# A change to a kernel

A Trainium2 kernel in raw Bass. Each change is traced through the code before it is run; then its result is given, and at the end why.

## The inputs

From the reference program:

~~~python
kernel_name = 'mk_seq_preln_d1_jaxref_r4_8a8dcb'
~~~

The reference program's inputs, by name, type and shape:

~~~text
L0_attn_x: float32 [4, 1024, 512]
L0_attn_Wq: float32 [512, 512]
L0_attn_bq: float32 [512]
L0_attn_Wk: float32 [512, 512]
L0_attn_bk: float32 [512]
L0_attn_Wv: float32 [512, 512]
L0_attn_bv: float32 [512]
L0_attn_Wo: float32 [512, 512]
L0_attn_bo: float32 [512]
L0_ffn_gate_up_packed: int32 [2816, 64]
L0_ffn_gate_up_scales: float16 [4, 2816]
L0_ffn_down_packed: int32 [512, 176]
L0_ffn_down_scales: float16 [11, 512]
~~~

## The kernel

This version passes the check below. Parts that the changes do not touch are left out, as marked.

~~~python
from contextlib import ExitStack
import numpy as np
import concourse.bass as bass
from concourse import mybir
P = 128
BATCH, SEQ, F = 4, 1024, 512
HEADS, HD = 8, 64
PAIRS = HEADS // 2
KT = F // P
ST = SEQ // P
NC = 512
FFN = 1408
FI = FFN // P
GROUPS = F // P
NIB = 8
LN_EPS, RMS_EPS = 1e-5, 1e-6
SCORE_SCALE = HEADS ** -0.5
UNITS = PAIRS * ST * 2
PV_UNITS = 4
# ... lines 20 to 25 stand in the diff
class Ring:
    def __init__(self, uses, banks):
        self.number = {u: n for n, u in enumerate(uses)}
        self.bank = {u: n % banks for n, u in enumerate(uses)}
        self.turn = {u: n // banks for n, u in enumerate(uses)}
        self.total = len(uses)
# ... lines 32 to 39 stand in the diff
    for p in range(PAIRS):
        for n, u in enumerate((1, 5, 9, 12) if 0 < p < PAIRS - 1 else (5, 8, 10, 13)):
# ... lines 42 to 48 stand in the diff
def build(nc, x, Wq, bq, Wk, bk, Wv, bv, Wo, bo, gu_packed, gu_scales, d_packed, d_scales, out):
    f32, f32r, i32, f16 = mybir.dt.float32, mybir.dt.float32r, mybir.dt.int32, mybir.dt.float16
    ctx = ExitStack()
# ... lines 52 to 57 stand in the diff
        minus_half = ctx.enter_context(nc.sbuf_tensor("minus_half", [P, 4], f32))
        consts_of = {
# ... lines 60 to 62 left out
            "bq": consts[:, P + 64:P + 64 + PAIRS],
# ... lines 64 to 71 stand in the diff
    ALU, ACT = mybir.AluOpType, mybir.ActivationFunctionType
    GW, DW = F // NIB, FFN // NIB
# ... lines 74 to 78 left out
    TILES = [("gu", t) for t in range(2 * FI)] + [("down", i) for i in range(FI)]
    BANKS = 8
    ring = Ring(TILES, BANKS)
    ctx = ExitStack()
    with ctx:
        sb = lambda name, shape, dt: ctx.enter_context(nc.sbuf_tensor(name, shape, dt))
        sem = lambda name: ctx.enter_context(nc.semaphore(name))
# ... lines 86 to 96 left out
        psum = ctx.enter_context(nc.psum_tensor("prep_psum", [P, BANKS, NC], f32))
# ... lines 98 to 219 left out
        def _(pe):
# ... lines 221 to 226 left out
            for n, (kind, t) in enumerate(TILES):
# ... lines 228 to 231 left out
                if ring.turn[kind, t]:
                    pe.wait_ge(tile_staged[ring.bank[kind, t]], ring.turn[kind, t])
                for q in range(4):
                    at = t * F + q * P if kind == "gu" else 2 * FI * F + q * FFN + t * P
# ... lines 236 to 249 stand in the diff
    PROBS = 4
    ctx = ExitStack()
    with ctx:
        sb = lambda name, shape, dt=f32: ctx.enter_context(nc.sbuf_tensor(name, shape, dt))
        sem = lambda name: ctx.enter_context(nc.semaphore(name))
        wq, wk, wv, wo = (sb(n, [P, KT, F]) for n in ("wq", "wk", "wv", "wo"))
        bv_rows, bo_rows = sb("bv_rows", [P, F]), sb("bo_rows", [P, F])
        x_in = sb("x_in", [P, 2, F])
        stats = sb("stats", [P, 2, 6])
        mean_var = sb("mean_var", [P, 2, 2])
        var_eps = sb("var_eps", [P, 2, 1])
        rstd = sb("rstd", [P, 2, 1])
        shift = sb("shift", [P, 2, 1])
        xn = sb("xn", [P, 2, F])
# ... lines 264 to 273 left out
        probs = sb("probs", [P, PROBS, SEQ])
        probsT = sb("probsT", [P, 2, ST, 2, PV_TOKENS])
        recip_cols = sb("recip_cols", [P, 2, PV_TOKENS])
# ... lines 277 to 282 stand in the diff
        wqk_loaded, wv_loaded, wo_loaded = sem("wqk_loaded"), sem("wv_loaded"), sem("wo_loaded")
        x_loaded = [sem(f"x_loaded{n}") for n in range(2)]
# ... lines 285 to 290 stand in the diff
        rstd_ready = sem("rstd_ready")
        shift_ready = sem("shift_ready")
        norm_done = sem("norm_done")
# ... lines 294 to 304 left out
        general_done = sem("general_done")
        emptied = [sem(f"general_emptied{n}") for n in range(2)]
        block = ctx.enter_context(nc.Block(name="attention"))
        def done(use, b=None):
            if b is None:
                return first.number[use] + 1
            return b * body.total + (first.total + body.number[use] + 1)
        def empty(use, b=None):
            if b is None:
                return first.turn[use] + 1
            return b * body.turns[0] + (first.turns[0] + body.turn[use] + 1)
# ... lines 316 to 327 left out
        def _(sp):
            def load_x(i, source, free):
# ... lines 330 to 335 stand in the diff
            sp.dma_start(wk[:], Wk.rearrange("(t p) n -> p t n", p=P)).then_inc(wqk_loaded, 16)
            for i in range(2, ST):
                load_x(i, x_tiles[i], i - 1)
            sp.dma_start(wv[:], Wv.rearrange("(t p) n -> p t n", p=P)).then_inc(wv_loaded, 16)
# ... lines 340 to 343 left out
            with sp.Fori(0, BATCH) as b:
# ... lines 345 to 348 left out
                for i in range(ST):
                    use = ("wo", i)
                    sp.wait_ge(emptied[body.bank[use]], empty(use, b))
                    sp.dma_start(tile_at(x1_scratch, b * ST + i), x1_out[:, i % 2, :]).then_inc(stored[i % 2], 16)
# ... lines 353 to 360 stand in the diff
            def inverse_std(i, count):
                pool.wait_ge(var_ready, count)
                nc.gpsimd.tensor_tensor(rstd[:, i % 2, :], var_eps[:, i % 2, :], minus_half[:, 0:1],
                                        ALU.pow).then_inc(rstd_ready, 1)
            def low_parts(use, count, ops_before):
# ... lines 366 to 370 left out
                for h in range(2):
                    own, other = slice(h * HD, (h + 1) * HD), slice((1 - h) * HD, (2 - h) * HD)
                    for m, rows in enumerate((other,) if n < 2 else (own, other)):
                        nc.gpsimd.tensor_tensor(low[rows, h, tok], qk_full[own, n % 2, :],
# ... lines 375 to 380 stand in the diff
                low_parts(("qk", 0, n), n + 1, low_ops(n))
            pool.wait_ge(wo_loaded, 32)
            with pool.Fori(0, BATCH) as b:
                for g in range(UNITS):
                    for i in range(ST):
                        if stats_unit(i) == g:
                            inverse_std(i, b * ST + (ST + i + 1))
                    for use in filler[g]:
# ... lines 389 to 398 stand in the diff
                kind = use[0]
                ring = first if b is None else body
                bank = ring.bank[use]
                if kind == "xt":
                    act.wait_ge(general_done, done(use, b))
                    i = use[1]
                    nc.scalar.activation(xnT[:, :, i * P:(i + 1) * P], general_psum[:, bank, :].rearrange(
                        "p (k t) -> p k t", k=KT), ACT.Copy).then_inc(emptied[bank], 1)
                if kind == "qk":
                    _, p, n = use
                    act.wait_ge(general_done, done(use, b))
                    if split is not None:
                        act.wait_ge(low_ready, split)
                    bias, scale = (bq_scaled[:, p:p + 1], SCORE_SCALE) if n < 2 else (consts_of["bk"](p), 1.0)
                    nc.scalar.activation(qk_full[:, n % 2, :], general_psum[:, bank, :], ACT.Identity, bias=bias,
                                         scale=scale).then_inc(emptied[bank], 1)
                if kind == "pv":
                    c = use[1]
                    act.wait_ge(general_done, done(use, b))
                    nc.scalar.activation(recip_cols[:, c % 2, :], general_psum[:, bank, PV_TOKENS:],
                                         ACT.Copy).then_inc(cols_ready, 1)
            def copy_transposed(g, b):
                _, st, h = unit(g)
                c = g // PV_UNITS
                act.wait_ge(transposed, b * (2 * UNITS) + (2 * PROBS + 2 * g + 1))
# ... lines 424 to 429 stand in the diff
                copy_out(("xt", i))
            for n in range(4):
                copy_out(("qk", 0, n), None, low_ops(n - 1) if n >= 2 else None)
            with act.Fori(0, BATCH) as b:
                for g in range(UNITS + LAG):
                    short = g >= UNITS or not filler[g]
                    if g >= LAG and short:
# ... lines 437 to 442 stand in the diff
                                             accum_out=sums[:, g // PV_UNITS % 2, g % PV_UNITS:g % PV_UNITS + 1],
                                             ).then_inc(exp_done, 1)
                        for use in filler[g]:
                            copy_out(use, b, b * low_ops(QK_ROW) + low_ops(3 + qk_order[use])
                                     if use[0] == "qk" else None)
# ... lines 448 to 453 stand in the diff
                s = i % 2
                dve.wait_ge(x_loaded[s], loads)
                nc.vector.bn_stats(stats[:, s, :], x_in[:, s, :]).then_inc(stats_step, 1)
                dve.wait_ge(stats_step, tile * 2 + 1)
                dve.sem_inc(stats_seen, 1)
                nc.vector.bn_aggr(mean_var[:, s, :], stats[:, s, :]).then_inc(stats_step, 1)
                dve.wait_ge(stats_step, tile * 2 + 2)
                nc.vector.tensor_scalar(var_eps[:, s, :], mean_var[:, s, 1:2], LN_EPS, None,
                                        ALU.add).then_inc(var_ready, 1)
            def normalise(i, tile, slot_read=None):
                s = i % 2
                dve.wait_ge(rstd_ready, tile + 1)
                nc.vector.scalar_tensor_tensor(shift[:, s, :], mean_var[:, s, 0:1], -1.0, rstd[:, s, :], ALU.mult,
                                               ALU.mult).then_inc(shift_ready, 1)
                dve.wait_ge(shift_ready, tile + 1)
                if slot_read is not None:
                    dve.wait_ge(general_done, slot_read)
                nc.vector.tensor_scalar(xn[:, s, :], x_in[:, s, :], rstd[:, s, :], shift[:, s, :], ALU.mult,
                                        ALU.add).then_inc(norm_done, 1)
            def high_parts(use, b=None):
# ... lines 474 to 478 left out
                for h in range(2):
                    own, other = slice(h * HD, (h + 1) * HD), slice((1 - h) * HD, (2 - h) * HD)
# ... lines 481 to 488 stand in the diff
                                            ALU.add).then_inc(emptied[bank], 1)
                if kind == "pv":
                    c = use[1]
                    p, tok = place(c)
                    dve.wait_ge(cols_ready, b * PV_CHUNKS + (c + 1))
                    nc.vector.tensor_tensor(featsT[:, p, tok], general_psum[:, bank, 0:PV_TOKENS],
                                            recip_cols[:, c % 2, :], ALU.mult).then_inc(emptied[bank], 1)
                if kind == "wo":
                    i = use[1]
                    dve.wait_ge(general_done, done(use, b))
                    dve.wait_ge(residual_ready, b * ST + (i + 1))
                    if i < 2:
# ... lines 501 to 508 stand in the diff
                dve.wait_ge(transposed, b * (2 * UNITS) + (2 * PROBS + 2 * g + 2))
# ... lines 510 to 519 left out
            for i in range(ST + 1):
                if i < ST:
                    tile_stats(i, 16 * (i // 2 + 1), i)
                if i:
                    normalise(i - 1, i - 1, done(("xt", i - 3)) if i >= 3 else None)
# ... lines 525 to 530 stand in the diff
                        dve.wait_ge(scores_done, b * UNITS + (g + 1))
# ... lines 532 to 549 left out
        def _(pe):
            def project(use, b=None):
# ... lines 552 to 577 left out
                elif kind == "pv":
# ... lines 579 to 589 left out
                    for m in range(PV_UNITS // 2):
# ... lines 591 to 596 stand in the diff
                        feats = ("pv", PV_CHUNKS - 1)
                        pe.wait_ge(emptied[body.bank[feats]], empty(feats, b))
                    for p in range(PAIRS):
                        last = nc.tensor.matmul(out_bank, featsT[:, p, i * P:(i + 1) * P], wo[:, p, :],
# ... lines 601 to 627 left out
            pe.wait_ge(emptied[first.bank["xt", ST - 1]], empty(("xt", ST - 1)))
            pe.wait_ge(wqk_loaded, 32)
# ... lines 630 to 635 stand in the diff
                    if g < UNITS:
# ... lines 637 to 644 left out
                for use in tail:
                    project(use, b)
# ... lines 647 to 661 stand in the diff
    first_uses, body_uses, last_uses = ffn_uses()
    first, body, last_ring = Ring(first_uses, BANKS), Ring(body_uses, BANKS), Ring(last_uses, BANKS)
    BODIES = CHUNKS - 1
    SLOTS = 3
    out_tiles = out.rearrange("b (t p) f -> (b t) p f", p=P)
    ctx = ExitStack()
    with ctx:
# ... lines 669 to 684 stand in the diff
        h = sb("h", [P, SLOTS, NC])
# ... lines 686 to 692 left out
        mean_square = sb("mean_square", [P, CT])
# ... lines 694 to 710 stand in the diff
        h_ready = sem("h_ready")
# ... lines 712 to 723 left out
        class Phase:
            def __init__(self, c, ring, chunk):
                self.c, self.ring, self.chunk = c, ring, chunk
            def bank(self, use):
                return self.ring.bank[use]
            def done(self, use):
                return self.total(body.total, first.total) + self.ring.number[use] + 1
            def turn(self, use):
                bank = self.ring.bank[use]
                return self.total(body.turns[bank], first.turns[bank]) + self.ring.turn[use]
            def total(self, per_body, before):
                if self.ring is first:
                    return 0
# ... lines 737 to 743 stand in the diff
                return self.chunk_of(use) * FI + use[1]
        def phases(eng, program):
            program(Phase(None, first, 0), first_uses)
            with eng.Fori(0, BODIES) as c:
                program(Phase(c, body, c), body_uses)
# ... lines 749 to 756 stand in the diff
        def down_slot(i, j):
            return down_part[:, i % SLOTS, {1: 0, 3: 1, 2: 2}[j], :]
        def freed(i, count):
            back = {0: FI % SLOTS, 1: FI % SLOTS, 2: FI % SLOTS + SLOTS}.get(i, SLOTS)
# ... lines 761 to 769 left out
        def _(sp):
            x1_chunks = x1_scratch.rearrange("(c r) p f -> c p r f", r=CT)
# ... lines 772 to 779 stand in the diff
                for r in range(CT):
                    sp.wait_ge(out_ready, c * CT + (r + 1))
# ... lines 782 to 798 stand in the diff
            load_residual(BODIES)
            store(BODIES)
        @block.gpsimd
        def _(pool):
            def program(ph, uses):
                for use in uses:
                    kind = use[0]
                    if kind == "gate_up":
                        _, i, n = use
                        s, which = i % SLOTS, n // GROUPS
                        if n % GROUPS == GROUPS - 1:
                            tile = ph.tile(use)
                            pool.wait_ge(emptied[ph.bank(use)], emptied_value(ph, use))
                            wait_freed(pool, (silu_ready, h_ready)[which], i, tile)
# ... lines 813 to 820 stand in the diff
                        _, i, j = use
                        if i and on_gpsimd(i, j):
                            pool.wait_ge(emptied[ph.bank(use)], emptied_value(ph, use))
# ... lines 824 to 829 left out
            def inverse_rms(chunk):
# ... lines 831 to 840 stand in the diff
            def program(ph, uses):
                for use in uses:
                    kind, bank = use[0], ph.bank(use)
                    if kind == "gate_up":
# ... lines 845 to 855 left out
                        if n == 2 * GROUPS - 1:
# ... lines 857 to 864 stand in the diff
                            target = down_slot(i, j) if i else yT[:, j, :]
                            if i > SLOTS and on_gpsimd(i - SLOTS, j):
                                act.wait_ge(y_added, added(ph, i - SLOTS, j))
                            act.wait_ge(products_done, ph.done(use))
                            nc.scalar.activation(target, psum[:, bank, :], ACT.Copy,
# ... lines 870 to 880 stand in the diff
                        if r == 0:
                            act.wait_ge(y_free, ph.chunk + 1)
                        nc.scalar.activation(y[:, r, :], psum[:, bank, :], ACT.Copy).then_inc(emptied[bank], 1)
# ... lines 884 to 890 stand in the diff
                if r or ph.ring is last_ring:
# ... lines 892 to 907 stand in the diff
            def multiply_h(i, tile):
                dve.wait_ge(silu_ready, tile + 1)
                dve.wait_ge(up_sum_ready, tile + 1)
                nc.vector.tensor_tensor(h[:, i % SLOTS, :], silu[:, i % SLOTS, :], gate_up_sum[:, i % SLOTS, 1, :],
                                        ALU.mult).then_inc(h_ready, 1)
            def low_h(i, tile):
                dve.wait_ge(h_high_ready, tile + 1)
# ... lines 915 to 934 stand in the diff
                                        ).then_inc(mean_ready, 1)
            def finish(chunk):
                dve.wait_ge(inv_rms_ready, chunk + 1)
# ... lines 938 to 941 left out
            def program(ph, uses):
                for use in uses:
                    kind, bank = use[0], ph.bank(use)
                    if kind == "gate_up":
# ... lines 946 to 948 left out
                        if n % 2:
# ... lines 950 to 952 left out
                            nc.vector.scalar_tensor_tensor(part[:, s, n // 2, :], psum[:, bank, :],
                                                           group_scale(use), part[:, s, n // 2, :], ALU.mult,
                                                           ALU.add).then_inc(emptied[bank], 1)
                        if n == GROUPS - 1 and i:
                            multiply_h(i - 1, tile - 1)
# ... lines 958 to 969 stand in the diff
                                finish(ph.chunk)
                    elif kind == "down":
# ... lines 972 to 986 left out
                        if j == KT - 1:
# ... lines 988 to 991 left out
                            if i == FI - 3:
# ... lines 993 to 1012 stand in the diff
            def program(ph, uses):
                for use in uses:
                    kind, bank = use[0], ph.bank(use)
                    if not (ph.ring is first and first.turn[use] == 0):
                        pe.wait_ge(emptied[bank], ph.turn(use))
                    if kind == "gate_up":
# ... lines 1019 to 1032 stand in the diff
                            pe.wait_ge(h_low_ready, ph.tile(use) + 1)
                        for moving in (h_high, h_low):
# ... lines 1035 to 1046 stand in the diff
                            for j in range(KT):
                                if on_gpsimd(FI - 1, j):
                                    pe.wait_ge(y_added, added(ph, FI - 1, j))
                                else:
                                    own = ("down", FI - 1, j)
                                    pe.wait_ge(emptied[ph.bank(own)], emptied_value(ph, own))
                        for j in range(KT):
# ... lines 1054 to 1059 stand in the diff
        "L0_attn_bo", "L0_ffn_gate_up_packed", "L0_ffn_gate_up_scales", "L0_ffn_down_packed", "L0_ffn_down_scales"]
def kernel(**inputs):
# ... lines 1062 to 1067 left out
    for name in _INS:
        a = _np.ascontiguousarray(inputs[name])
        arrays[f"in_{name}_dram"] = a
        args.append(nc.dram_tensor(f"in_{name}_dram", a.shape, _mybir.dt.from_np(a.dtype), kind="ExternalInput").ap())
    for i, (shape, dtype) in enumerate(_OUTS):
        dt = _mybir.dt.from_np(_np.dtype(dtype))
        args.append(nc.dram_tensor(f"out_{i}_dram", shape, dt, kind="ExternalOutput").ap())
# ... lines 1075 to 1077 left out
~~~

## The check

Each version is built for the chip and then run in the instruction-level simulator with its race detector on. The run must end, and the outputs must be finite and agree with the reference within bounds. A version can fail by a data race, a semaphore race, a deadlock, NaN or inf, wrong values, a read of memory that it has not written, or a refusal by the build. The simulator fills memory that was never written with NaN and refuses most reads of bytes that still belong to an earlier tile.

## Change 1, to the kernel above

~~~diff
--- before.py
+++ after.py
@@ -20,6 +20,7 @@
 LAG = 2
 CHUNKS = BATCH * SEQ // NC
 CT = NC // P
+EARLY_V = 2
 AHEAD = 4
 def on_gpsimd(i, j):
     return j % 2 == 1 or j == 2 and i in (3, 6)
@@ -32,8 +33,8 @@
         self.turns = [len(uses[k::banks]) for k in range(banks)]
 def attention_schedule():
     filler = {g: [] for g in range(UNITS)}
-    for g in range(4):
-        filler[g] += [("v", 2 * g), ("v", 2 * g + 1)]
+    for i in range(EARLY_V, ST):
+        filler[i - EARLY_V].append(("v", i))
     for c in range(UNITS // PV_UNITS - 1):
         filler[PV_UNITS * c + PV_UNITS + LAG + 1].append(("pv", c))
     per_pair = UNITS // PAIRS
@@ -42,7 +43,11 @@
             filler[per_pair * p + u].append(("qk", (p + 1) % PAIRS, n))
     for i in range(ST):
         filler[per_pair * (PAIRS - 1) - ST // 2 + 1 + i].insert(0, ("xt", i))
-    tail = [("pv", UNITS // PV_UNITS - 1)] + [("wo", i) for i in range(ST)]
+    tail = [("pv", UNITS // PV_UNITS - 1)]
+    for i in range(ST + 2):
+        tail.append(("wo", i) if i < ST else ("v", i - ST))
+        if i >= 2:
+            tail.append(("x1t", i - 2))
     return filler, tail
 def stats_unit(i):
     return UNITS // PAIRS * (PAIRS - 1) - ST // 2 + 1 + i - 2
@@ -52,6 +57,7 @@
     with ctx:
         ffn_values = nc.dram_tensor("ffn_values", (FI, P, 3 * F), f32, kind="Internal").ap()
         x1_scratch = nc.dram_tensor("x1_scratch", (BATCH * ST, P, F), f32, kind="Internal").ap()
+        x_parts_scratch = nc.dram_tensor("x_parts_scratch", (CHUNKS, P, 2, KT, NC), f32, kind="Internal").ap()
         ident = ctx.enter_context(nc.sbuf_tensor("ident", [P, P], f32))
         consts = ctx.enter_context(nc.sbuf_tensor("consts", [P, 2 * P], f32))
         bq_scaled = ctx.enter_context(nc.sbuf_tensor("bq_scaled", [P, PAIRS], f32))
@@ -64,8 +70,9 @@
         }
         build_prep(nc, gu_packed, gu_scales, d_packed, d_scales, bq, bk, ident, consts, consts_of, bq_scaled,
                    minus_half, ffn_values)
-        build_attention(nc, x, Wq, Wk, Wv, bv, Wo, bo, ident, consts_of, bq_scaled, minus_half, x1_scratch)
-        build_ffn(nc, x1_scratch, ffn_values, ident, consts_of, minus_half, out)
+        build_attention(nc, x, Wq, Wk, Wv, bv, Wo, bo, ident, consts_of, bq_scaled, minus_half, x1_scratch,
+                        x_parts_scratch)
+        build_ffn(nc, x1_scratch, x_parts_scratch, ffn_values, ident, consts_of, minus_half, out)
 def build_prep(nc, gu_packed, gu_scales, d_packed, d_scales, bq, bk, ident, consts, consts_of, bq_scaled,
                minus_half, ffn_values):
     f32, i32, f16 = mybir.dt.float32, mybir.dt.int32, mybir.dt.float16
@@ -236,14 +243,16 @@
                     last = nc.tensor.transpose(psum[:, ring.bank[kind, t], q * P:(q + 1) * P],
                                                values[:, at:at + P], ident[:])
                 last.then_inc(tiles_transposed, 1)
-def build_attention(nc, x, Wq, Wk, Wv, bv, Wo, bo, ident, consts_of, bq_scaled, minus_half, x1_scratch):
+def build_attention(nc, x, Wq, Wk, Wv, bv, Wo, bo, ident, consts_of, bq_scaled, minus_half, x1_scratch,
+                    x_parts_scratch):
     f32, f32r = mybir.dt.float32, mybir.dt.float32r
     ALU, ACT, AX = mybir.AluOpType, mybir.ActivationFunctionType, mybir.AxisListType
     filler, tail = attention_schedule()
     PER_PAIR = UNITS // PAIRS
     PV_CHUNKS = UNITS // PV_UNITS
     PV_TOKENS = PV_UNITS // 2 * P
-    first = Ring([("xt", i) for i in range(ST)] + [("qk", 0, n) for n in range(4)], 2)
+    first = Ring([("xt", i) for i in range(ST)] + [("qk", 0, n) for n in range(4)]
+                 + [("v", i) for i in range(EARLY_V)], 2)
     body = Ring([u for g in range(UNITS) for u in filler[g]] + tail, 2)
     assert first.total % 2 == 0 and body.total % 2 == 0
     qk_order = {u: n for n, u in enumerate(u for g in range(UNITS) for u in filler[g] if u[0] == "qk")}
@@ -277,6 +286,14 @@
         featsT = sb("featsT", [P, PAIRS, SEQ])
         residual = sb("residual", [P, 2, F])
         x1_out = sb("x1_out", [P, 2, F])
+        x1_stats = sb("x1_stats", [P, 2, 6])
+        x1_mean_var = sb("x1_mean_var", [P, 2, 2])
+        x1_var_eps = sb("x1_var_eps", [P, 2, 1])
+        x1_minus_mean = sb("x1_minus_mean", [P, 2, 1])
+        x1_rstd = sb("x1_rstd", [P, 2, 1])
+        x1_shift = sb("x1_shift", [P, 2, 1])
+        x1n = xn
+        x1_parts = probs[:, PROBS - 2:, :].bitcast(f32r).rearrange("p s (n k t) -> p s n k t", n=2, k=KT)
         score_psum = ctx.enter_context(nc.psum_tensor("score_psum", [P, 2, SEQ], f32))
         transpose_psum = ctx.enter_context(nc.psum_tensor("transpose_psum", [P, 2, NC], f32))
         general_psum = ctx.enter_context(nc.psum_tensor("general_psum", [P, 2, NC], f32))
@@ -285,6 +302,12 @@
         residual_loaded = [sem(f"residual_loaded{n}") for n in range(2)]
         stored = [sem(f"x1_stored{n}") for n in range(2)]
         last_row_stored = sem("last_row_stored")
+        parts_stored = [sem(f"x1_parts_stored{n}") for n in range(2)]
+        x1_step, x1_stats_seen = sem("x1_step"), sem("x1_stats_seen")
+        x1_rstd_ready = sem("x1_rstd_ready")
+        x1_shift_ready = sem("x1_shift_ready")
+        x1_norm_done = sem("x1_norm_done")
+        x1_high_ready = sem("x1_high_ready")
         residual_ready = sem("residual_ready")
         stats_step, stats_seen = sem("stats_step"), sem("stats_seen")
         var_ready = sem("var_ready")
@@ -330,6 +353,13 @@
                 if free is not None:
                     sp.wait_ge(norm_done, free)
                 sp.dma_start(x_in[:, i % 2, :], source).then_inc(x_loaded[i % 2], 16)
+            def store_parts(b, i):
+                use = ("x1t", i)
+                sp.wait_ge(emptied[body.bank[use]], empty(use, b))
+                chunk = x_parts_scratch[bass.ds(b * (ST // CT) + i // CT, 1)].rearrange("a p n k t -> (a p) n k t")
+                for part in range(2):
+                    sp.dma_start(chunk[:, part, :, i % CT * P:(i % CT + 1) * P],
+                                 x1_parts[:, i % 2, part].bitcast(f32)).then_inc(parts_stored[i % 2], 16)
             load_x(0, x_tiles[0], None)
             load_x(1, x_tiles[1], None)
             sp.dma_start(wq[:], Wq.rearrange("(t p) n -> p t n", p=P)).then_inc(wqk_loaded, 16)
@@ -353,8 +383,13 @@
                     if i + 2 < ST:
                         sp.dma_start(residual[:, i % 2, :],
                                      tile_at(x_tiles, b * ST + (i + 2))).then_inc(residual_loaded[i % 2], 16)
+                    if i >= 2:
+                        store_parts(b, i - 2)
+                for i in range(ST - 2, ST):
+                    store_parts(b, i)
                 for n in range(2):
                     sp.wait_ge(stored[n], b * (16 * ST // 2) + 16 * ST // 2)
+                    sp.wait_ge(parts_stored[n], b * (32 * ST // 2) + 32 * ST // 2)
                 sp.sem_inc(last_row_stored, 1)
         @block.gpsimd
         def _(pool):
@@ -375,6 +410,14 @@
                                                 parts[own, h, tok].bitcast(f32), ALU.subtract
                                                 ).then_inc(low_ready, 1)
                         pool.wait_ge(low_ready, ops_before + ((1 if n < 2 else 2) * h + m + 1))
+            def scale_of_x1(i, b):
+                s = i % 2
+                pool.wait_ge(x1_step, b * (4 * ST) + (4 * i + 4))
+                nc.gpsimd.tensor_tensor(x1_rstd[:, s, :], x1_var_eps[:, s, :], minus_half[:, 0:1],
+                                        ALU.pow).then_inc(x1_rstd_ready, 1)
+                pool.wait_ge(x1_rstd_ready, b * ST + (i + 1))
+                nc.gpsimd.tensor_tensor(x1_shift[:, s, :], x1_minus_mean[:, s, :], x1_rstd[:, s, :],
+                                        ALU.mult).then_inc(x1_shift_ready, 1)
             for i in range(ST):
                 inverse_std(i, i + 1)
             for n in range(4):
@@ -389,10 +432,13 @@
                         if use[0] == "qk":
                             low_parts(use, b * QK_ROW + (4 + qk_order[use] + 1),
                                       b * low_ops(QK_ROW) + low_ops(4 + qk_order[use]))
-                for i in range(ST):
-                    pool.wait_ge(residual_loaded[i % 2], b * (16 * ST // 2) + 16 * (i // 2 + 1))
-                    nc.gpsimd.tensor_tensor(residual[:, i % 2, :], residual[:, i % 2, :], bo_rows[:],
-                                            ALU.add).then_inc(residual_ready, 1)
+                for i in range(ST + 1):
+                    if i < ST:
+                        pool.wait_ge(residual_loaded[i % 2], b * (16 * ST // 2) + 16 * (i // 2 + 1))
+                        nc.gpsimd.tensor_tensor(residual[:, i % 2, :], residual[:, i % 2, :], bo_rows[:],
+                                                ALU.add).then_inc(residual_ready, 1)
+                    if i:
+                        scale_of_x1(i - 1, b)
         @block.scalar
         def _(act):
             def copy_out(use, b=None, split=None):
@@ -424,6 +470,19 @@
                 nc.scalar.activation(probsT[:, c % 2, 0:4, h, st % 2 * P:(st % 2 + 1) * P],
                                      transpose_psum[:, 0, :].rearrange("p (k t) -> p k t", k=4),
                                      ACT.Copy).then_inc(copied_low, 1)
+            def normalise_x1(i, b):
+                act.wait_ge(x1_shift_ready, b * ST + (i + 1))
+                nc.scalar.activation(x1n[:, i % 2, :], x1_out[:, i % 2, :], ACT.Identity, bias=x1_shift[:, i % 2, :],
+                                     scale=x1_rstd[:, i % 2, :]).then_inc(x1_norm_done, 1)
+            def high_x1(i, b):
+                use = ("x1t", i)
+                if i < 2:
+                    act.wait_ge(last_row_stored, b + 1)
+                else:
+                    act.wait_ge(parts_stored[i % 2], b * (32 * ST // 2) + 32 * (i // 2))
+                act.wait_ge(general_done, done(use, b))
+                nc.scalar.activation(x1_parts[:, i % 2, 0], general_psum[:, body.bank[use], :].rearrange(
+                    "p (k t) -> p k t", k=KT), ACT.Copy).then_inc(x1_high_ready, 1)
             act.sem_inc(exp_done, 2)
             act.sem_inc(copied_low, 1)
             for i in range(ST):
@@ -437,6 +496,8 @@
                         copy_transposed(g - LAG, b)
                     if g < UNITS:
                         act.wait_ge(max_ready, b * UNITS + (g + 1))
+                        if g == PROBS - 2:
+                            act.wait_ge(last_row_stored, b + 1)
                         act.wait_ge(transposed, b * (2 * UNITS) + (2 * g + 2))
                         nc.scalar.activation(probs[:, g % PROBS, :], score_psum[:, g % 2, :], ACT.Exp,
                                              bias=neg_max[:, g % PROBS, :],
@@ -448,6 +509,11 @@
                     if g >= LAG and not short:
                         copy_transposed(g - LAG, b)
                 copy_out(tail[0], b)
+                for n, use in enumerate(tail):
+                    if use[0] == "x1t":
+                        high_x1(use[1], b)
+                    if n and tail[n - 1][0] == "wo":
+                        normalise_x1(tail[n - 1][1], b)
         @block.vector
         def _(dve):
             def tile_stats(i, loads, tile):
@@ -481,8 +547,8 @@
                     for rows in ((own,) if n < 2 else (own, other)):
                         last = nc.vector.tensor_copy(high[rows, h, tok], qk_full[own, n % 2, :])
                 last.then_inc(high_ready, 1)
-            def copy_out(use, b):
-                kind, bank = use[0], body.bank[use]
+            def copy_out(use, b=None):
+                kind, bank = use[0], (first if b is None else body).bank[use]
                 if kind == "v":
                     dve.wait_ge(general_done, done(use, b))
                     nc.vector.tensor_tensor(v[:, use[1], :], general_psum[:, bank, :], bv_rows[:],
@@ -501,8 +567,29 @@
                         dve.wait_ge(last_row_stored, b + 1)
                     else:
                         dve.wait_ge(stored[i % 2], b * (16 * ST // 2) + 16 * (i // 2))
+                        dve.wait_ge(x1_norm_done, b * ST + (i - 1))
                     nc.vector.tensor_tensor(x1_out[:, i % 2, :], general_psum[:, bank, :], residual[:, i % 2, :],
                                             ALU.add).then_inc(emptied[bank], 1)
+                    stats_of_x1(use, b)
+                if kind == "x1t":
+                    i = use[1]
+                    dve.wait_ge(x1_high_ready, b * ST + (i + 1))
+                    nc.vector.tensor_tensor(x1_parts[:, i % 2, 1], general_psum[:, bank, :].rearrange(
+                        "p (k t) -> p k t", k=KT), x1_parts[:, i % 2, 0].bitcast(f32), ALU.subtract
+                        ).then_inc(emptied[bank], 1)
+            def stats_of_x1(use, b):
+                i = use[1]
+                s, before = i % 2, b * (4 * ST) + 4 * i
+                dve.wait_ge(emptied[body.bank[use]], empty(use, b))
+                nc.vector.bn_stats(x1_stats[:, s, :], x1_out[:, s, :]).then_inc(x1_step, 1)
+                dve.wait_ge(x1_step, before + 1)
+                dve.sem_inc(x1_stats_seen, 1)
+                nc.vector.bn_aggr(x1_mean_var[:, s, :], x1_stats[:, s, :]).then_inc(x1_step, 1)
+                dve.wait_ge(x1_step, before + 2)
+                nc.vector.tensor_scalar(x1_var_eps[:, s, :], x1_mean_var[:, s, 1:2], LN_EPS, None,
+                                        ALU.add).then_inc(x1_step, 1)
+                nc.vector.tensor_scalar(x1_minus_mean[:, s, :], x1_mean_var[:, s, 0:1], -1.0, None,
+                                        ALU.mult).then_inc(x1_step, 1)
             def copy_transposed(g, b):
                 _, st, h = unit(g)
                 c = g // PV_UNITS
@@ -525,6 +612,8 @@
             for n in range(4):
                 high_parts(("qk", 0, n))
             dve.wait_ge(wv_loaded, 32)
+            for i in range(EARLY_V):
+                copy_out(("v", i))
             with dve.Fori(0, BATCH) as b:
                 for g in range(UNITS + LAG):
                     if g < UNITS:
@@ -591,6 +680,12 @@
                         last = nc.tensor.transpose(out_bank[:, PV_TOKENS + m * P:PV_TOKENS + (m + 1) * P],
                                                    recip_wide[:, c % 2, 2 * m:2 * m + 2, :].rearrange(
                                                        "p u d -> p (u d)"), ident[:])
+                elif kind == "x1t":
+                    i = use[1]
+                    pe.wait_ge(x1_norm_done, b * ST + (i + 1))
+                    for k in range(KT):
+                        last = nc.tensor.transpose(out_bank[:, k * P:(k + 1) * P], x1n[:, i % 2, k * P:(k + 1) * P],
+                                                   ident[:])
                 elif kind == "wo":
                     i = use[1]
                     if i == 0:
@@ -630,6 +725,8 @@
             for n in range(4):
                 project(("qk", 0, n))
             pe.wait_ge(wv_loaded, 32)
+            for i in range(EARLY_V):
+                project(("v", i))
             pe.wait_ge(wo_loaded, 32)
             with pe.Fori(0, BATCH) as b:
                 for g in range(UNITS + LAG):
@@ -647,15 +744,14 @@
 def ffn_uses():
     gate_up = lambda i: [("gate_up", i, n) for n in range(2 * GROUPS)]
     down = lambda i: [("down", i, j) for j in range(KT)]
-    transposed = [("xt", r) for r in range(CT)]
     back = [("y", r) for r in range(CT)]
-    first = transposed + gate_up(0) + gate_up(1) + gate_up(2) + down(0) + gate_up(3)
+    first = gate_up(0) + gate_up(1) + gate_up(2) + down(0) + gate_up(3)
     shared = down(1) + [u for i in range(AHEAD, FI - 1) for u in gate_up(i) + down(i - 2)] + gate_up(FI - 1)
-    body = (shared + transposed + down(FI - 3) + down(FI - 2) + gate_up(0) + down(FI - 1) + gate_up(1) + back
+    body = (shared + down(FI - 3) + down(FI - 2) + gate_up(0) + down(FI - 1) + gate_up(1) + back
             + gate_up(2) + down(0) + gate_up(3))
     last = shared + down(FI - 3) + down(FI - 2) + down(FI - 1) + back
     return first, body, last
-def build_ffn(nc, x1_scratch, ffn_values, ident, consts_of, minus_half, out):
+def build_ffn(nc, x1_scratch, x_parts_scratch, ffn_values, ident, consts_of, minus_half, out):
     f32, f32r = mybir.dt.float32, mybir.dt.float32r
     ALU, ACT, AX = mybir.AluOpType, mybir.ActivationFunctionType, mybir.AxisListType
     BANKS = 8
@@ -669,16 +765,8 @@
         sb = lambda name, shape, dt=f32: ctx.enter_context(nc.sbuf_tensor(name, shape, dt))
         sem = lambda name: ctx.enter_context(nc.semaphore(name))
         w = sb("w", [P, FI, 3 * KT, P], f32r)
-        x1 = sb("x1", [P, CT, F])
         residual = sb("residual2", [P, CT, F])
-        stats = sb("stats2", [P, CT, 6])
-        mean_var = sb("mean_var2", [P, CT, 2])
-        var_eps = sb("var_eps2", [P, CT])
-        rstd = sb("rstd2", [P, CT])
-        shift = sb("shift2", [P, CT])
-        xn = sb("xn2", [P, CT, F])
-        x_high = sb("x_high", [P, KT, NC], f32r)
-        x_low = sb("x_low", [P, KT, NC], f32r)
+        x_parts = sb("x_parts", [P, 2, 2, KT, NC], f32r)
         part = sb("part", [P, SLOTS, 4, NC])
         gate_up_sum = sb("gate_up_sum", [P, SLOTS, 2, NC])
         silu = sb("silu", [P, SLOTS, NC])
@@ -694,17 +782,10 @@
         inv_rms = sb("inv_rms", [P, CT])
         psum = ctx.enter_context(nc.psum_tensor("ffn_psum", [P, BANKS, NC], f32))
         w_loaded = [sem(f"w_loaded{i}") for i in range(FI)]
-        x1_loaded = sem("x1_loaded")
+        x_loaded = sem("x_parts_loaded")
         residual_loaded = sem("residual2_loaded")
-        stats_done, stats_seen = sem("stats_done2"), sem("stats_seen2")
-        aggregated = sem("aggregated2")
-        var_ready = sem("var_ready2")
-        rstd_ready = sem("rstd_ready2")
-        shift_ready = sem("shift_ready2")
-        norm_done = sem("norm_done2")
         products_done = sem("products_done")
         emptied = [sem(f"bank_emptied{n}") for n in range(BANKS)]
-        x_high_ready = sem("x_high_ready")
         gate_sum_ready = sem("gate_sum_ready")
         up_sum_ready = sem("up_sum_ready")
         silu_ready = sem("silu_ready")
@@ -737,7 +818,7 @@
                 return self.chunk * per_body + before
             def chunk_of(self, use):
                 kind, i = use[0], use[1]
-                if self.ring is body and (kind == "xt" or kind == "gate_up" and i < AHEAD or kind == "down" and i == 0):
+                if self.ring is body and (kind == "gate_up" and i < AHEAD or kind == "down" and i == 0):
                     return self.chunk + 1
                 return self.chunk
             def tile(self, use):
@@ -749,8 +830,6 @@
             program(Phase(None, last_ring, BODIES), last_uses)
         def emptied_value(ph, use):
             return ph.turn(use) + 1
-        def next_chunk(ph):
-            return ph.chunk + 1
         ADDS = [(i, j) for i in range(1, FI) for j in range(KT) if on_gpsimd(i, j)]
         def added(ph, i, j):
             return ph.chunk * len(ADDS) + (ADDS.index((i, j)) + 1)
@@ -772,8 +851,12 @@
             def chunk_at(c):
                 return x1_chunks[c] if isinstance(c, int) else \
                     x1_chunks[bass.ds(c, 1)].rearrange("a p r f -> (a p) r f")
-            def load_x1(c):
-                sp.dma_start(x1[:], chunk_at(c)).then_inc(x1_loaded, 16)
+            def load_x(c):
+                source = x_parts_scratch[c] if isinstance(c, int) else \
+                    x_parts_scratch[bass.ds(c, 1)].rearrange("a p n k t -> (a p) n k t")
+                slot = x_parts[:, c] if isinstance(c, int) else \
+                    x_parts[:, bass.ds(c % 2, 1)].rearrange("p a n k t -> p (a n) k t")
+                sp.dma_start(slot.bitcast(f32), source).then_inc(x_loaded, 16)
             def load_residual(c):
                 sp.dma_start(residual[:], chunk_at(c)).then_inc(residual_loaded, 16)
             def store(c):
@@ -782,17 +865,16 @@
                     sp.dma_start(tile_at(out_tiles, c * CT + r), y[:, r, :]).then_inc(out_stored, 16)
                 sp.wait_ge(out_stored, c * (16 * CT) + 16 * CT)
                 sp.sem_inc(y_free, 1)
-            load_x1(0)
+            load_x(0)
             for i in range(FI):
                 sp.dma_start(w[:, i].rearrange("p k n -> p (k n)").bitcast(f32),
                              ffn_values[i]).then_inc(w_loaded[i], 16)
             sp.sem_inc(y_free, 1)
             load_residual(0)
-            sp.wait_ge(norm_done, CT)
-            load_x1(1)
+            load_x(1)
             with sp.Fori(0, BODIES - 1) as c:
-                sp.wait_ge(norm_done, c * CT + 2 * CT)
-                load_x1(c + 2)
+                sp.wait_ge(products_done, Phase(c, body, c).done(("gate_up", FI - 1, 2 * GROUPS - 1)))
+                load_x(c + 2)
                 store(c)
                 load_residual(c + 1)
             store(BODIES - 1)
@@ -813,8 +895,6 @@
                             nc.gpsimd.tensor_tensor(gate_up_sum[:, s, which, :], part[:, s, 2 * which, :],
                                                     part[:, s, 2 * which + 1, :], ALU.add
                                                     ).then_inc((gate_sum_ready, up_sum_ready)[which], 1)
-                        if ph.ring is body and i == FI - 3 and n == 2:
-                            inverse_std(next_chunk(ph))
                         if ph.ring is body and i == AHEAD - 1 and n == 2:
                             inverse_rms(ph.chunk)
                     elif kind == "down":
@@ -831,10 +911,6 @@
                 pool.wait_ge(mean_ready, chunk + 1)
                 nc.gpsimd.tensor_tensor(inv_rms[:], mean_square[:], minus_half[:, 0:CT], ALU.pow
                                         ).then_inc(inv_rms_ready, 1)
-            def inverse_std(chunk):
-                pool.wait_ge(var_ready, chunk + 1)
-                nc.gpsimd.tensor_tensor(rstd[:], var_eps[:], minus_half[:, 0:CT], ALU.pow).then_inc(rstd_ready, 1)
-            inverse_std(0)
             phases(pool, program)
         @block.scalar
         def _(act):
@@ -857,8 +933,6 @@
                             act.wait_ge(gate_sum_ready, ph.tile(use) + 1)
                             nc.scalar.activation(silu[:, s, :], gate_up_sum[:, s, 0, :],
                                                  ACT.Silu).then_inc(silu_ready, 1)
-                        if ph.ring is body and (i, n) in NORMALISE_AT:
-                            normalise(next_chunk(ph), NORMALISE_AT.index((i, n)))
                     elif kind == "down":
                         _, i, j = use
                         if on_gpsimd(i, j) or i == 0 and j % 2:
@@ -870,11 +944,6 @@
                                                  scale=consts_of["down"](i, j)).then_inc(emptied[bank], 1)
                         if (i, j) == (FI - 3, KT - 1):
                             round_h(FI - 1, ph.chunk * FI + (FI - 1))
-                    elif kind == "xt":
-                        r = use[1]
-                        act.wait_ge(products_done, ph.done(use))
-                        nc.scalar.activation(x_high[:, :, r * P:(r + 1) * P], psum[:, bank, :].rearrange(
-                            "p (k t) -> p k t", k=KT), ACT.Copy).then_inc(x_high_ready, 1)
                     elif kind == "y":
                         r = use[1]
                         act.wait_ge(products_done, ph.done(use))
@@ -884,7 +953,6 @@
                 if ph.ring is last_ring:
                     for r in range(CT):
                         square_y(ph, r)
-            NORMALISE_AT = ((FI - 3, 7), (FI - 2, 3), (FI - 2, 7), (FI - 1, 3))
             def square_y(ph, r):
                 use = ("y", r)
                 act.wait_ge(emptied[ph.bank(use)], emptied_value(ph, use))
@@ -892,16 +960,10 @@
                     act.wait_ge(square_ready, ph.chunk * CT + r)
                 nc.scalar.activation(square[:], y[:, r, :], ACT.Square, scale=F ** -0.5,
                                      accum_out=square_sum[:, r:r + 1]).then_inc(square_ready, 1)
-            def normalise(chunk, r):
-                act.wait_ge(shift_ready, chunk + 1)
-                nc.scalar.activation(xn[:, r, :], x1[:, r, :], ACT.Identity, bias=shift[:, r:r + 1],
-                                     scale=rstd[:, r:r + 1]).then_inc(norm_done, 1)
             def round_h(i, tile):
                 act.wait_ge(h_ready, tile + 1)
                 nc.scalar.activation(h_high[:, i % SLOTS, :], h[:, i % SLOTS, :],
                                      ACT.Copy).then_inc(h_high_ready, 1)
-            for r in range(CT):
-                normalise(0, r)
             phases(act, program)
         @block.vector
         def _(dve):
@@ -915,20 +977,6 @@
                 nc.vector.tensor_tensor(h_low[:, i % SLOTS, :], h[:, i % SLOTS, :],
                                         h_high[:, i % SLOTS, :].bitcast(f32), ALU.subtract
                                         ).then_inc(h_low_ready, 1)
-            def tile_stats(chunk, r):
-                dve.wait_ge(x1_loaded, chunk * 16 + 16)
-                nc.vector.bn_stats(stats[:, r, :], x1[:, r, :]).then_inc(stats_done, 1)
-                dve.wait_ge(stats_done, chunk * CT + (r + 1))
-                dve.sem_inc(stats_seen, 1)
-                nc.vector.bn_aggr(mean_var[:, r, :], stats[:, r, :]).then_inc(aggregated, 1)
-            def variances(chunk):
-                dve.wait_ge(aggregated, chunk * CT + CT)
-                nc.vector.tensor_scalar(var_eps[:], mean_var[:, :, 1], LN_EPS, None, ALU.add
-                                        ).then_inc(var_ready, 1)
-            def chunk_shift(chunk):
-                dve.wait_ge(rstd_ready, chunk + 1)
-                nc.vector.scalar_tensor_tensor(shift[:], mean_var[:, :, 0], -1.0, rstd[:], ALU.mult,
-                                               ALU.mult).then_inc(shift_ready, 1)
             def add_eps(chunk):
                 dve.wait_ge(square_ready, chunk * CT + CT)
                 nc.vector.tensor_scalar(mean_square[:], square_sum[:], RMS_EPS, None, ALU.add
@@ -958,12 +1006,6 @@
                         if n == 2 * GROUPS - 1 and (i == 1 or i == FI - 1):
                             low_h(i - 1, tile - 1)
                         if ph.ring is body:
-                            if n == 2 * GROUPS - 1 and i in range(FI - 7, FI - 3):
-                                tile_stats(next_chunk(ph), i - (FI - 7))
-                            if n == 0 and i == FI - 3:
-                                variances(next_chunk(ph))
-                            if n == 6 and i == FI - 3:
-                                chunk_shift(next_chunk(ph))
                             if i == AHEAD - 1 and n == 0:
                                 add_eps(ph.chunk)
                             if i == AHEAD - 1 and n == 2 * GROUPS - 1:
@@ -993,20 +1035,9 @@
                                 multiply_h(FI - 1, ph.chunk * FI + (FI - 1))
                             if i == FI - 2:
                                 low_h(FI - 1, ph.chunk * FI + (FI - 1))
-                    elif kind == "xt":
-                        r = use[1]
-                        dve.wait_ge(x_high_ready, ph.chunk_of(use) * CT + (r + 1))
-                        tok = slice(r * P, (r + 1) * P)
-                        nc.vector.tensor_tensor(x_low[:, :, tok], psum[:, bank, :].rearrange(
-                            "p (k t) -> p k t", k=KT), x_high[:, :, tok].bitcast(f32), ALU.subtract
-                            ).then_inc(emptied[bank], 1)
                 if ph.ring is last_ring:
                     add_eps(ph.chunk)
                     finish(ph.chunk)
-            for r in range(CT):
-                tile_stats(0, r)
-            variances(0)
-            chunk_shift(0)
             phases(dve, program)
         @block.tensor
         def _(pe):
@@ -1019,14 +1050,13 @@
                         _, i, n = use
                         which, k = n // GROUPS, n % GROUPS
                         if n == 0 and i == 0:
-                            for r in range(CT):
-                                xt = ("xt", r)
-                                pe.wait_ge(emptied[ph.bank(xt)], emptied_value(ph, xt))
+                            pe.wait_ge(x_loaded, ph.chunk_of(use) * 16 + 16)
                         if n == 0 and not (ph.ring is body and i < AHEAD):
                             pe.wait_ge(w_loaded[i], 16)
-                        for moving in (x_high, x_low):
-                            last = nc.tensor.matmul(psum[:, bank, :], w[:, i, which * KT + k, :], moving[:, k, :],
-                                                    start=moving is x_high, stop=moving is x_low)
+                        for part in range(2):
+                            last = nc.tensor.matmul(psum[:, bank, :], w[:, i, which * KT + k, :],
+                                                    x_part(ph.chunk_of(use), part, k), start=part == 0,
+                                                    stop=part == 1)
                     elif kind == "down":
                         _, i, j = use
                         if j == 0:
@@ -1035,12 +1065,6 @@
                             last = nc.tensor.matmul(psum[:, bank, :], w[:, i, 2 * KT + j, :],
                                                     moving[:, i % SLOTS, :], start=moving is h_high,
                                                     stop=moving is h_low)
-                    elif kind == "xt":
-                        r = use[1]
-                        pe.wait_ge(norm_done, ph.chunk_of(use) * CT + (r + 1))
-                        for k in range(KT):
-                            last = nc.tensor.transpose(psum[:, bank, k * P:(k + 1) * P],
-                                                       xn[:, r, k * P:(k + 1) * P], ident[:])
                     elif kind == "y":
                         r = use[1]
                         if r == 0:
@@ -1054,6 +1078,10 @@
                             last = nc.tensor.transpose(psum[:, bank, j * P:(j + 1) * P],
                                                        yT[:, j, r * P:(r + 1) * P], ident[:])
                     last.then_inc(products_done, 1)
+            def x_part(chunk, part, k):
+                if isinstance(chunk, int):
+                    return x_parts[:, chunk % 2, part, k, :]
+                return x_parts[:, bass.ds(chunk % 2, 1), part, k, :].rearrange("p a t -> p (a t)")
             phases(pe, program)
 _OUTS = [((BATCH, SEQ, F), "float32")]
 _INS = ["L0_attn_x", "L0_attn_Wq", "L0_attn_bq", "L0_attn_Wk", "L0_attn_bk", "L0_attn_Wv", "L0_attn_bv", "L0_attn_Wo",
~~~

### Trace

**Step 1. Hunks in order.**
- Constants and schedule: `EARLY_V = 2`; "v" tiles 2..7 go to `filler[0..5]`; the tail gains "x1t" 0..7 and "v" 0, 1.
- `build`: DRAM `x_parts_scratch`, (8, 128, 2, 4, 512).
- Attention: `first` gains two "v" uses. New small x1 stats tiles. `x1n = xn`, and `x1_parts` lies over probs slots 2 and 3. Eight new semaphores.
- SP: `store_parts`, and the batch-end wait on `parts_stored`.
- Pool: `scale_of_x1`. ACT: `normalise_x1`, `high_x1`, and a wait before exp of g = 2. DVE: `stats_of_x1` and x1t low parts. PE: "x1t" transposes and early "v".
- FFN: the xt uses, statistics, `x1`, `xn2`, `x_high` and `x_low` go. `x_parts` [P,2,2,4,512] comes, with semaphore `x_loaded` in place of `x1_loaded`, new SP pacing, a PE wait, and `x_part`.

**Step 2. Attention rings.** `first` is 8+4+2 = 14. The body is v 6, pv 15, qk 16, xt 8, tail 1+8+2+8 = 19, total 64. Both are even, so the assertion holds and each bank has 32 body turns. In the ring v7, qk(1,0) and pv0 follow each other, so if PE waits for its bank as usual, pv0 comes after v7 is emptied. The lines of `project` that hold that wait are left out.

**Step 3. Tail order and deadlock.** The tail is pv, wo0, wo1, wo2, x1t0, wo3, x1t1, ..., wo7, x1t5, v0, x1t6, v1, x1t7. ACT runs normalise 0, normalise 1, high 0, normalise 2, high 1, normalise 3, and so on.
- First trip: DVE wo2 needs `x1_norm_done` ≥ 1. That needs Pool's scale 0, which Pool reaches after residual 1 and before it waits for residual 2. No cycle.
- Middle trip: wo4 needs residual 4, which SP loads at i = 2 before `store_parts(0)`. high 2 needs `parts_stored[0]` ≥ 32, from `store_parts(0)`, which needs only x1t0.
- Last trip: wo7 needs residual 7, loaded at SP's i = 5, behind `store_parts(2)` at i = 4. DVE does x1t2 before wo5. high 7 needs `parts_stored[1]` ≥ 96, from `store_parts(5)` at SP's i = 7.

No engine waits on something behind itself.

**Step 4. Is probs still in use when `x1_parts` is written?** high 0 waits for `general_done` of x1t0. PE reaches that after its transposes of units 62 and 63, so slots 2 and 3 have been read. In the next batch `act.wait_ge(last_row_stored, b + 1)` before exp of g = 2 comes after SP waited `parts_stored` at `b * 128 + 128`; a batch gives each slot 4 stores × 32 = 128. Closed.

**Step 5. xn shared with the next batch.** ACT writes xn slot 0 only after wo0's statistics, and PE issues wo0 after xt 7. normalise 2 follows high 0, which waited for x1t0 to finish. In the next batch DVE's `normalise` comes after it waited `x1_high_ready` for x1t7. Closed both ways.

**Step 6. Small x1 tiles.** `x1_step` counts 4 per tile and 32 per batch; Pool waits for 4i+4. The slot of tile i is rewritten at tile i+2, where DVE has waited `x1_norm_done` ≥ b*8+i+1, so Pool's and ACT's reads are over. `x1_out` is held by that wait and by `stored`. Shapes are [P,1] for scale and bias. ACT and DVE read PSUM and GpSimd does not, as the Trainium skill requires ("PSUM — Partial Sum Buffer").

**Step 7. DRAM hand-over.** Chunk index b*2 + i//4 is at most 7, and the destination [128, 4, 128] matches the source. SP waits for all the stores before it ends.

**Step 8. FFN rings.** `first` is 24+4+8 = 36, the body 136, `last` 100. At the seam after `first`, down(1) takes banks 0..3, which gate_up(3) n = 4..7 just used, a reuse distance of 4. `turn` adds `first.turns[bank]` per bank (5 for 0..3, 4 for 4..7), so counts stay right. The same pair of uses met at distance 4 when the body held 140. Space shrinks: `x_parts` is 32768 bytes, while `x1`, `xn2`, `x_high` and `x_low` were 4 × 8192 plus statistics.

**Step 9. Slot reuse of `x_parts`.** `load_x(c + 2)` writes slot c%2 after `products_done` reaches gate_up(10, 7) of chunk c, the last reader of that slot. PE matmuls complete in order, so this write-after-read closes.

**Step 10. Does `x_loaded` name the chunk that has landed?** PE waits `pe.wait_ge(x_loaded, ph.chunk_of(use) * 16 + 16)`, which is 16 for chunk 0. SP now issues

`load_x(0)`, eleven weight loads each on its own `w_loaded[i]`, `sp.sem_inc(y_free, 1)`, `load_residual(0)`, `load_x(1)`.

Before the change, `sp.wait_ge(norm_done, CT)` stood between the two loads. `norm_done` depended on `x1_loaded` ≥ 16, so load 0 had landed before load 1 was issued. That wait is removed, and nothing printed replaces it: the waits inside `store` come later, and the weight loads wait for nothing.

Both loads increment the one semaphore `x_loaded`. The Trainium skill ("DMA: Bandwidth & Descriptors") says a DMA's 16 counts come from engines that finish independently, that completion is not FIFO per issuing engine, and that two DMAs in flight on one semaphore let a wait for the first pass on the second's counts. So the wait for 16 can be met by a mixture of load 0 and load 1.

**Step 11. Does it heal in the loop?** At c = 0, SP waits for gate_up(10, 7) of chunk 0 and issues `load_x(2)`. That wait implies only that PE saw chunk 0. PE's wait for chunk 1, `x_loaded` ≥ 32, stands later in body 0, at gate_up(0). Load 1 may therefore still be in flight when load 2 is issued, and 32 can be met by counts of load 2. The first trip repeats the ambiguity.

**Step 12. Comparison with the other loads.** `residual2_loaded` has `load_residual(c + 1)` behind `store(c)`, whose `out_ready` waits lie behind the residual's use. `parts_stored` is waited at full totals with no later store in flight on that slot. Only `x_loaded` has two unordered DMAs and an intermediate wait.

**Step 13. Weighing.** The attention half appears sound. The FFN half lets different increments satisfy `x_loaded` ≥ 16. The missing order follows from the code on every schedule, so a detector should meet it at the first gate_up wait. An actual unfinished read of `x_parts` is only possible, depending on timing, and ranks below. Left-out lines of `project` remain a lesser doubt. The forecast is a semaphore race on `x_loaded`.

Verdict before the run: it fails with a semaphore race (chance of passing: 12 in 100).

### Result

The version failed with a semaphore race.

~~~text
SemaphoreRace: PE (I-7477) waits for semaphore $176 x_parts_loaded >= 16, which can be met by SP (I-5562) (incremented it to 16) and also by SP (I-5576) (incremented it to 32): on hardware the wait may pass after either.
~~~

## Trying a fix

Steps 10 and 11 found this. I-5562, which takes `x_parts_loaded` to 16, is `load_x(0)`; I-5576, to 32, is `load_x(1)`. A repair must order each load after the one before; since slots follow a register, waits on SP suit better than one semaphore per slot.

~~~diff
--- before.py
+++ after.py
@@ -872,7 +872,9 @@
             sp.sem_inc(y_free, 1)
             load_residual(0)
+            sp.wait_ge(x_loaded, 16)
             load_x(1)
             with sp.Fori(0, BODIES - 1) as c:
                 sp.wait_ge(products_done, Phase(c, body, c).done(("gate_up", FI - 1, 2 * GROUPS - 1)))
+                sp.wait_ge(x_loaded, c * 16 + 32)
                 load_x(c + 2)
                 store(c)
~~~

Load k + 1 is now issued only after load k has landed, so its increments follow all those that PE's wait for 16 * (k + 1) counts. At trip c, loads 0 to c + 1 total 16c + 32, so the wait is reachable and SP waits only for its own earlier loads. No space or count changes. The remaining risk is a later fault in the FFN that this message hid, such as the moved bank seams. A pass is likely. Chance of passing: 82 in 100.

The patched version passed the check.

The run confirms that the two waits together remove the race and that no later FFN fault was hidden behind it in the simulator; the patched version was not run on a chip. This cures the fault and gives up the overlap of successive `x_parts` loads: SP now waits for one to land before issuing the next, and what stands behind that wait in SP's order waits too. The wait inside the loop was not tested alone. The try's "must order each load after the one before" is too strict: a load whose increments come after PE's wait for the earlier load would be safe too.

## Why change 1 failed

An increment that a wait did not count is safe when it is ordered after that wait, or after the increments that the wait counted; the second load's was ordered after neither. The Trainium skill ("DMA: Bandwidth & Descriptors") gives the reason on the hardware. Inside the loop, the removed `sp.wait_ge(norm_done, c * CT + 2 * CT)` had given the same order as the wait that step 10 names.

A chip is exposed too: in the loop PE could read an unfinished slot 1. The eleven weight loads and the residual load issued between `load_x(0)` and `load_x(1)` do not order them, and the change was not run on a chip.

The trace in hindsight. The forecast was right, by the right cause. Step 10 decided it, and step 11 extended it to the loop, where the patched version also adds a wait; the loop's fault was not run on its own. Steps 2 and 13 rested on the left-out lines of `project`; the patched version runs the same attention code, which settles those doubts for the simulator.

To carry over. When a change deletes a stage whose semaphore also paced a stream of loads, check that each later load on one shared semaphore is still ordered after the wait that counts the earlier load, or after that load's full count; a wait on the last reader of one slot does not show that the load into the other slot has landed.
